# A change to a kernel

A Trainium2 kernel in raw Bass. Each change is traced through the code before it is run; then its result is given, and at the end why.

## The inputs

From the reference program:

~~~python
kernel_name = 'mk_xattn_ffn_d1_seqx_r4_a3f61a'
~~~

The reference program's inputs, by name, type and shape:

~~~text
x: float32 [2, 1024, 256]
ctx_1024: float32 [2, 64, 256]
L0_xattn_Wq: float32 [256, 16, 64]
L0_xattn_Wk: float32 [256, 16, 64]
L0_xattn_Wv: float32 [256, 16, 64]
L0_xattn_Wth1: float32 [16, 16]
L0_xattn_Wth2: float32 [16, 16]
L0_xattn_Wo: float32 [16, 64, 256]
L0_ffn_centroids: float32 [8, 256]
L0_ffn_ln_g: float32 [256]
L0_ffn_ln_b: float32 [256]
L0_ffn_w1: float32 [8, 256, 1024]
L0_ffn_b1: float32 [8, 1024]
L0_ffn_w2: float32 [8, 1024, 256]
L0_ffn_b2: float32 [8, 256]
~~~

## The kernel

This version passes the check below. Parts that the changes do not touch are left out, as marked.

~~~python
import concourse.bass as bass
from concourse import mybir
from contextlib import ExitStack
P = 128
B, Q, C = 2, 1024, 256
K, H, D = 64, 16, 64
T = B * Q // P
CC = C // P
HD = H * D
K8 = 8
KG = K // K8
GROUPS = B * KG
COLS = H * K
E, F = 8, 1024
FC = F // P
CAP = B * Q // E
ST = CAP // P
# ... lines 18 to 33 left out
L_SUM, L_OUT = 256, 384
A_TOT, A_RANK, A_CAND, A_BITS, A_NEG = 256, 288, 336, 338, 340
def build(nc, x, xT, ctxT, wqT, wk, wv, wo, wth1, wth2T, centT, gb, w1, b1, w2, b2, consts, iconsts, digits, out):
# ... lines 37 to 40 left out
    with ExitStack() as top:
        def sb(name, shape, dt=f32, ctx=top):
            return ctx.enter_context(nc.sbuf_tensor(name, shape, dt))
        def sem(name):
            return top.enter_context(nc.semaphore(name))
        pair = [top.enter_context(nc.psum_tensor(f"pair{i}", [P, 1024], f32)) for i in range(4)]
        bank = [pair[i // 2][:, i % 2 * 512:(i % 2 + 1) * 512] for i in range(8)]
# ... lines 48 to 55 left out
        b1s = sb("b1s", [P, E * FC])
# ... lines 57 to 68 left out
        w2p = sb("w2p", [P, 2, 2, FC, C], f32r)
# ... lines 70 to 77 left out
        G = sb("G", [P, GB, ST, 2 * C])
        w2early = G[:, 2:4].rearrange("p b a c -> p (b a c)").rearrange("p (f c) -> p f c", f=FC)
        yF = sb("yF", [P, CC, CAP])
        yT = sb("yT", [P, 2, 2, CC, CAP], f32r)
        hT = sb("hT", [P, 2, FC, CAP])
        hp = sb("hp", [P, 2, FC, CAP], f32r)
        sb("rest_of_factors", [P, 2 * B * CC * COLS + 2 * GROUPS * C - 2 * GB * ST * C - 5 * CC * CAP - 4 * FC * CAP])
# ... lines 85 to 93 left out
        S = sb("S", [P, E, T])
# ... lines 95 to 114 left out
        idx = sb("idx", [P, E, ST], i32)
        xTp = sb("xTp", [P, 2, 2, C], f32r)
        with ExitStack() as prep:
            wrep = sb("wrep", [P, 2, H], f32, prep)
            mix = sb("mix", [P, 2, H, K8], f32, prep)
            AB = sb("AB", [P, 2, CC, GROUPS, H, K8], f32, prep)
# ... lines 121 to 127 left out
            ABT = sb("ABT", [P, 2, GROUPS, C], f32, prep)
        w1s = sb("w1s", [P, 2, CC, F])
        w2s = sb("w2s", [P, 2, FC, C])
# ... lines 131 to 134 left out
            row = sb("row", [P, 2, 2 * C], f32, tiles)
            yTs = sb("yTs", [P, 2, C], f32, tiles)
        w1p = sb("w1p", [P, 2, 2, CC, F], f32r)
        s_in = {n: sem("in_" + n) for n in ("cst", "ctx", "wk", "wv", "wq0", "wq1", "wo", "rep", "small", "x", "xT", "b2", "dig", "w2early")}
        s_consts, s_ones, s_mix = sem("consts_made"), sem("ones_made"), sem("mix_made")
        s_fill, s_evA, s_evD = sem("bank_filled"), sem("filled_copied_act"), sem("filled_copied_dve")
        s_bn1, s_mv1, s_ve1, s_r1 = sem("x_stats"), sem("x_mean_var"), sem("x_var_eps"), sem("x_rstd")
        s_wm, s_wcA, s_wcD = sem("wq_mean"), sem("wq_centred_act"), sem("wq_centred_dve")
        s_xTh, s_xTs = sem("xT_high"), sem("xT_rest")
        s_gc, s_gm, s_cent = sem("gain_centroids"), sem("their_means"), sem("centred_centroids")
        s_lg, s_mx, s_sub, s_exp = sem("logits_made"), sem("max_made"), sem("max_subtracted"), sem("exp_made")
        s_sum, s_rc, s_pn, s_pnD = sem("sum_made"), sem("recip_made"), sem("probs_made"), sem("last_probs_half_made")
        s_pT, s_pTh, s_pTs = sem("probs_transposed"), sem("probsT_high"), sem("probsT_rest")
        s_pv, s_x1, s_bn2, s_mv2 = sem("attn_made"), sem("x1_made"), sem("x1_stats"), sem("x1_mean_var")
        s_ve2 = sem("x1_var_eps")
        s_ln, s_yn, s_res = sem("ln_steps"), sem("yn_made"), sem("residual_made")
        s_row = [sem("row_stored_even"), sem("row_stored_odd")]
        s_yT, s_yTs, s_scp, s_sc = sem("yn_transposed"), sem("ynT_copied"), sem("scores_in_psum"), sem("scores_made")
        r_m, r_tr, r_cnt, r_tot = sem("masked_scores"), sem("scores_spread"), sem("counted"), sem("totals_made")
        r_j, r_int, r_neg, r_bits, r_cand = (sem("r_" + n) for n in ("sum", "sum_int", "neg", "bits", "cand"))
        r_ge, r_inc, r_rank, r_sel = sem("r_ge"), sem("r_inc"), sem("r_rank"), sem("r_sel")
        r_slt, r_slot, r_hl, r_pen1, r_pen, r_mpre = (sem("r_" + n) for n in ("slt", "slot", "hl", "pen1", "pen", "mpre"))
        r_loh, r_hoh, r_htk, r_init = sem("r_loh"), sem("r_hoh"), sem("r_htk"), sem("r_init")
        r_R, r_Rt, r_Rx, r_Rxm = sem("r_R"), sem("r_Rt"), sem("r_Rx"), sem("r_Rxm")
        r_idx = sem("r_idx")
        r_hist, r_hist0, r_first, r_firstj, r_firsts, r_atl = (sem("r_" + n) for n in ("hist", "hist_cleared", "first_totals", "first_sum", "first_state", "at_least"))
        e_w1 = [sem("w1_even"), sem("w1_odd")]
# ... lines 162 to 167 stand in the diff
        e_w2h, e_hh, e_pin, e_pout = sem("w2_high"), sem("hidden_high"), sem("w2_in_psum"), sem("part_split")
        e_o, e_rb, e_fin = sem("expert_out"), sem("residual_bias"), sem("rows_final")
        e_out = [sem(f"rows_scattered{i}") for i in range(GB * ST)]
        block = top.enter_context(nc.Block())
        def wait(eng, s, val):
            if isinstance(val, int) and val <= 0:
                return
            eng.wait_ge(s, val)
        def wait_alone(eng, s, val):
            wait(eng, s, val)
            if not isinstance(val, int):
                eng.nop(nofuse=True)
        def steps(eng, first, loop_from, loop_to, last, step):
            for i in range(first, loop_from):
                step(i, i % 2)
            with eng.Fori(loop_from, loop_to - 1, 2) as i:
                step(i, loop_from % 2)
                step(i + 1, 1 - loop_from % 2)
            for i in range(loop_to, last):
                step(i, i % 2)
        def live(t, n=T):
            return not isinstance(t, int) or 0 <= t < n
        def first_part(e):
            return 2 if e < SPLIT else 4
        def searches(k):
# ... lines 193 to 198 stand in the diff
            return bank[6 + i % 2]
        def par(t, u, lag):
            return (u - lag) % 2
        A_FIRST, A_LOOP, A_LOOP_END, A_LAST = -1, 7, 15, T + 4
        DRAIN = T
        SLOTS = E + 3
        PARTED = E - 2
        PART_ORDER = (tuple((E - 1, "w", n) for n in range(2)) + tuple((E - 2, "h", g) for g in range(FC // 2))
                      + tuple((E - 1, "w", n) for n in range(2, 4)) + tuple((E - 1, "h", g) for g in range(FC // 2)))
        LAST_DOWN = (0, 1, 2, 3, 4, 5, 8, 6, 7, 9, 10, 11, 12, 13, 14, 15)
        W1_PARTS = 4
        SPLIT = E - 2
        def is_last(t):
            return isinstance(t, int) and t == T - 1
        def probs_bank(t, g):
            return bank[g] if is_last(t) else bank[4 + g]
        def attn_bank(t):
            return bank[2] if is_last(t) else bank[6]
        def score_bank(t):
            return bank[3] if is_last(t) else bank[7]
        def normalise(eng, v, first, end):
            p4 = pr[:, v, :].rearrange("p (g i k) -> p g i k", g=KG, i=H)[:, first:end]
            return eng.tensor_tensor(p4, p4, rs[:, v, :].unsqueeze(1).unsqueeze(3).to_broadcast([P, end - first, H, K8]),
                                     ALU.mult)
        def search_bank(k):
            return bank[6 + k % 2]
        def state(k, col):
            return bank[7 - k % 2][:, col:col + 1].bitcast(i32)
# ... lines 227 to 230 left out
        def fill_bank(f):
            return bank[f % 8 if f < MIXED else MIXED_BANK[f - MIXED]]
# ... lines 233 to 244 left out
        def copy_fill(f, copy):
            src = bank[f % 8]
            if f < 4:
                side, g = f // 2, f % 2
                last = copy(kvT[:, side, 4 * g:4 * g + 4, :], src.rearrange("p (j n) -> p j n", j=4),
                            1.0 if side else D ** -0.5)
            elif f < 20:
                side, g = (f - 4) // 8, (f - 4) % 8
                cc, h = g // 4, g % 4 // 2 * 8 + g % 2
                last = copy(AB[:, side, cc, :, h:h + 7:2, :].rearrange("p g h k -> p h g k"),
                            src[:].rearrange("p (h g k) -> p h g k", h=4, g=GROUPS), 1.0)
            else:
                side, g = (f - 20) // 8, (f - 20) % 8
                last = copy(ABT[:, side, 2 * g:2 * g + 2, :], src[:].rearrange("p (g c) -> p g c", g=2), 1.0)
            return last
# ... lines 260 to 265 left out
        def _(sp):
# ... lines 267 to 279 left out
            sp.dma_start(b1s[:], b1).then_inc(s_in["small"], 16)
# ... lines 281 to 284 left out
            for e in range(2):
                sp.dma_start(w1s[:, e], w1[e].rearrange("(c p) f -> p c f", p=P)).then_inc(e_w1[e], 16)
                sp.dma_start(w2s[:, e], w2[e].rearrange("(c p) f -> p c f", p=P)).then_inc(e_w2[e], 16)
# ... lines 288 to 300 left out
            sp.dma_start(w2early, w2[PARTED].rearrange("(c p) f -> p c f", p=P)).then_inc(s_in["w2early"], 16)
            load_w1(2)
            for e in range(2, PARTED):
                v = e % 2
                load_w1(e + 1)
                sp.wait_ge(e_o, ST * (e - 1))
                sp.dma_start(w2s[:, v], w2[e].rearrange("(c p) f -> p c f", p=P)).then_inc(e_w2[v], 16)
            load_w1(E - 1)
            sp.wait_ge(e_o, ST * (E - 3))
            sp.dma_start(w2s[:, 0], w2[E - 1].rearrange("(c p) f -> p c f", p=P)).then_inc(e_w2[0], 16)
        @block.gpsimd
        def _(pool):
# ... lines 313 to 323 left out
            def x_root(h):
                half = slice(h * T // 2, (h + 1) * T // 2)
# ... lines 326 to 347 left out
            def attn(s, u):
                t = s + 1
                if live(t):
# ... lines 351 to 353 left out
                    nc.gpsimd.tensor_tensor(xTp[:, 1, v, :].rearrange("p (c n) -> p c n", c=CC), xTs[:, :, ds(t * P, P)],
                                            xTp[:, 0, v, :].bitcast(f32).rearrange("p (c n) -> p c n", c=CC),
                                            ALU.subtract).then_inc(s_xTs, 1)
# ... lines 357 to 372 left out
            pool.wait_ge(s_rc, T)
            normalise(nc.gpsimd, (T - 1) % 2, KG // 2, KG).then_inc(s_pn, 1)
            for t in range(T - 3, T):
                second_norm(t, t % 2)
            for v in range(2):
                pool.wait_ge(s_row[v], 16 * T // 2)
            pool.wait_ge(s_in["b2"], 16)
            def token_rows(e):
                pool.wait_ge(r_hoh, e + 1)
                if e > 0:
                    pool.wait_ge(r_R, e)
                nc.gpsimd.tensor_tensor(Htk[:], Hoh[:], tok.unsqueeze(2).to_broadcast([P, T, LO]), ALU.mult).then_inc(r_htk, 1)
            def gather(e):
                b = e % GB
                pool.wait_ge(r_idx, e + 1)
                if e == 2:
                    pool.wait_ge(e_w2l, FC // 2)
                for a in range(ST):
                    if e >= GB:
                        pool.wait_ge(e_out[ST * b + a], 16 * (e // GB))
                    pool.indirect_dma_start(
                        out=G[:, b, a, :], out_offset=None, in_=rows_dram,
                        in_offset=bass.IndirectOffsetOnAxis(ap=idx[:, e, a:a + 1], axis=0),
                    ).then_inc(e_g[ST * b + a], 16)
            def w1_rest(e, v, quarter):
                if quarter == 0:
                    pool.wait_ge(e_w1h, e + 1)
# ... lines 400 to 405 stand in the diff
                    nc.gpsimd.tensor_tensor(yT[:, 1, v, c, :], yF[:, c, :], yT[:, 0, v, c, :].bitcast(f32),
                                            ALU.subtract).then_inc(e_yl, 1)
            def bias(e):
                b = e % GB
                for a in range(ST):
                    pool.wait_ge(e_g[ST * b + a], 16 * (e // GB + 1))
                    nc.gpsimd.tensor_tensor(G[:, b, a, C:], G[:, b, a, C:], b2s[:, e, :], ALU.add).then_inc(e_rb, 1)
            def scatter(e):
                b = e % GB
                for a in range(ST):
                    pool.wait_ge(e_fin, ST * e + a + 1)
                    pool.indirect_dma_start(
                        out=out, out_offset=bass.IndirectOffsetOnAxis(ap=idx[:, e, a:a + 1], axis=0),
                        in_=G[:, b, a, C:], in_offset=None).then_inc(e_out[ST * b + a], 16)
            def early_w2_rest(n):
                if n == 0:
                    pool.wait_ge(e_w2e, 1)
                q = slice(2 * n, 2 * n + 2)
                nc.gpsimd.tensor_tensor(w2p[:, 0, 1, q], w2early[:, q], w2p[:, 0, 0, q].bitcast(f32),
                                        ALU.subtract).then_inc(e_w2l, 1)
            for k in range(SLOTS):
                e = k - 1
                if k == 0:
                    for quarter in range(W1_PARTS):
                        w1_rest(0, 0, quarter)
                    early_w2_rest(0)
                if 0 <= e < E:
                    v = e % 2
                    if e < E - 1:
                        token_rows(e)
                        if e > 0:
                            w1_rest(e, v, 0)
                        gather(e)
                        if e == 0:
                            for n in range(1, FC // 2):
                                early_w2_rest(n)
                        if e > 0:
                            for quarter in range(1, W1_PARTS):
                                w1_rest(e, v, quarter)
                    if e == E - 2:
                        token_rows(E - 1)
                    if e < E - 1:
                        y_rest(e, v)
# ... lines 449 to 454 stand in the diff
                if 0 <= k - 3 < E:
                    scatter(k - 3)
            for i in range(GB * ST):
                pool.wait_ge(e_out[i], 16 * E // GB)
        @block.scalar
        def _(act):
            def mixed_high(f):
                act.wait_ge(s_fill, f + 1)
                nc.scalar.activation(mixed(f, 0), fill_bank(f)[:], ACT.Copy).then_inc(s_evA, 1)
            def x_high(t, v):
                nc.scalar.activation(xTp[:, 0, v, :].rearrange("p (c n) -> p c n", c=CC), xTs[:, :, ds(t * P, P)],
                                     ACT.Copy).then_inc(s_xTh, 1)
            def centre(h):
                act.wait_ge(s_wm, 2 * h + 2)
                for j in (4 * h + 2, 4 * h + 3):
                    nc.scalar.activation(wqT_s[:, j, :], wqT_s[:, j, :], ACT.Identity, bias=wneg[:, j:j + 1]).then_inc(s_wcA, 1)
            for f in range(LATE):
                if f == 2:
                    centre(0)
                    centre(1)
                if f == 20:
                    act.wait_ge(s_in["cst"], 16)
                    nc.scalar.activation(exp_r[:], expand, ACT.Copy).then_inc(r_init, 1)
                if f == MIXED + 5:
                    act.wait_ge(s_in["xT"], 16)
                    for t in range(2):
                        x_high(t, t)
                if f >= MIXED:
                    mixed_high(f)
                elif f % 2 == 0:
                    act.wait_ge(s_fill, f + 1)
                    copy_fill(f, lambda to, src, scale: nc.scalar.activation(to, src, ACT.Copy, scale=scale)).then_inc(s_evA, 1)
# ... lines 487 to 489 left out
            def probs_high(t, v, g):
                wait(act, s_pT, 2 * t + g + 1)
                nc.scalar.activation(pT[:, 0, v, g * 512:(g + 1) * 512], probs_bank(t, g)[:], ACT.Copy).then_inc(s_pTh, 1)
            def store_rows(t, v):
# ... lines 494 to 496 left out
                nc.scalar.activation(row[:, v, 0:C], x1[:, v, :], ACT.Identity, scale=sc[:, v, 3:4],
                                     bias=sc[:, v, 5:6]).then_inc(s_yn, 1)
                wait(act, s_ln, 3 * t + 3)
                nc.scalar.activation(row[:, v, C:], x1[:, v, :], ACT.Identity, scale=sc[:, v, 6:7],
                                     bias=sc[:, v, 4:5]).then_inc(s_res, 1)
            def x1T_copy(t, v):
                wait(act, s_yT, t + 1)
                wait(act, s_scp, t - 1)
                nc.scalar.activation(yTs[:, v, :], score_bank(t)[:, 0:C], ACT.Copy).then_inc(s_yTs, 1)
# ... lines 506 to 544 left out
            def w1_high(e, v):
                act.wait_ge(e_w1[v], 16 * (e // 2 + 1))
                if e >= 2:
                    act.wait_ge(e_h, FC // 2 * (e - 1))
                nc.scalar.activation(w1p[:, 0, v], w1s[:, v], ACT.Copy).then_inc(e_w1h, 1)
            def rows(e, v):
                act.wait_ge(e_gT, ST * (e + 1))
                if e > 0:
                    act.wait_ge(e_yD, 1)
                    act.wait_ge(e_yl, CC * e - 1)
                if e >= 2:
                    act.wait_ge(e_h, FC // 2 * (e - 1))
                for to in (yT[:, 0, v], yF):
                    for c in range(CC):
                        nc.scalar.activation(to[:, c, :], bank[0][:, c * CAP:(c + 1) * CAP], ACT.Identity,
                                             scale=gbs[:, 0, c:c + 1], bias=gbs[:, 1, c:c + 1]).then_inc(e_yT, 1)
            def part_free(i):
                act.wait_ge(r_slt, 2 * E)
                if i >= 2:
                    act.wait_ge(e_pout, i - 1)
            def w2_part(e, n):
                act.wait_ge(e_w2[0], 16 * (E // 2))
                q = slice(2 * n, 2 * n + 2)
                nc.scalar.activation(w2p[:, e - PARTED, 0, q], w2s[:, 0, q], ACT.Copy).then_inc(e_w2h, 1)
                i = part(e, "w", n)
                part_free(i)
                nc.scalar.activation(part_bank(i).rearrange("p (f c) -> p f c", f=2), w2s[:, 0, q], ACT.Copy).then_inc(e_pin, 1)
            def hidden(e, v, g):
                act.wait_ge(e_h, FC // 2 * e + g + 1)
                if e >= 2 and g == 0 and not parted(e):
# ... lines 575 to 583 stand in the diff
            act.wait_ge(s_sc, T)
            for v in range(2):
                act.wait_ge(s_row[v], 16 * T // 2)
            for k in range(SLOTS):
                e, u = k - 2, k - 1
                rest = range(first_part(e) // 2, FC // 2) if 0 <= e < E else ()
                for g in rest[:1]:
                    hidden(e, e % 2, g)
                for g in rest[1:]:
# ... lines 593 to 598 stand in the diff
                    nc.scalar.activation(w2p[:, 0, 0], w2early, ACT.Copy).then_inc(e_w2e, 1)
                if 0 <= u < E:
                    rows(u, u % 2)
                    if u == E - 2:
# ... lines 603 to 608 stand in the diff
                        hidden(u, u % 2, g)
        @block.vector
        def _(dve):
            nc.vector.memset(ones_b[:], 1.0).then_inc(s_ones, 1)
            def mixed_rest(f):
                dve.wait_ge(s_evA, MIXED // 2 + f - MIXED + 1)
                nc.vector.tensor_tensor(mixed(f, 1), fill_bank(f)[:], mixed(f, 0).bitcast(f32), ALU.subtract).then_inc(s_evD, 1)
            def centre(h):
                q = slice(4 * h, 4 * h + 4)
                dve.wait_ge(s_in[f"wq{h}"], 16)
                nc.vector.tensor_reduce(wneg[:, q], wqT_s[:, q, :], AX.X, ALU.add).then_inc(s_wm, 1)
                dve.wait_ge(s_wm, 2 * h + 1)
                nc.vector.tensor_scalar(wneg[:, q], wneg[:, q], -1.0 / C, None, ALU.mult).then_inc(s_wm, 1)
                dve.wait_ge(s_wm, 2 * h + 2)
                for j in (4 * h, 4 * h + 1):
                    nc.vector.tensor_scalar(wqT_s[:, j, :], wqT_s[:, j, :], wneg[:, j:j + 1], None, ALU.add).then_inc(s_wcD, 1)
            def x_stats(t):
                dve.wait_ge(s_in["x"], 16)
                nc.vector.bn_stats(bst[:, t, :], xs[:, t, :]).then_inc(s_bn1, 1)
            def x_variance(h):
                for t in range(h * T // 2, (h + 1) * T // 2):
                    dve.wait_ge(s_bn1, t + 1)
                    nc.vector.bn_aggr(mv1[:, t, :], bst[:, t, :]).then_inc(s_mv1, 1)
                dve.wait_ge(s_mv1, (h + 1) * T // 2)
                half = slice(h * T // 2, (h + 1) * T // 2)
                nc.vector.tensor_scalar(r1[:, half], mv1[:, half, 1], EPS, None, ALU.add).then_inc(s_ve1, 1)
            for f in range(LATE):
                if f >= MIXED:
                    mixed_rest(f)
                elif f % 2 == 1:
                    dve.wait_ge(s_fill, f + 1)
                    copy_fill(f, lambda to, src, scale: nc.vector.tensor_scalar(to, src, scale, None, ALU.mult)).then_inc(s_evD, 1)
# ... lines 641 to 688 left out
            def probs_rest(t, v, g):
                q = slice(g * 512, (g + 1) * 512)
                wait(dve, s_pTh, 2 * t + g + 1)
                nc.vector.tensor_tensor(pT[:, 1, v, q], probs_bank(t, g)[:], pT[:, 0, v, q].bitcast(f32),
                                        ALU.subtract).then_inc(s_pTs, 1)
            def attn(s, u):
# ... lines 695 to 722 left out
                if live(t):
# ... lines 724 to 729 left out
                    nc.vector.tensor_tensor(pr[:, v, :].rearrange("p (g i k) -> p g i k", i=H, k=K8),
                                            pair[v][:].rearrange("p (g i k) -> p g i k", i=H, k=K8),
                                            mx[:, v, :].unsqueeze(1).unsqueeze(3).to_broadcast([P, KG, H, K8]),
                                            ALU.subtract).then_inc(s_sub, 1)
# ... lines 734 to 745 left out
                if isinstance(s, int) and s == 2:
                    dve.wait_ge(s_gm, 2)
                    for c in range(CC):
                        nc.vector.tensor_tensor(gcent[:, c, :], gcen0[:, c, :], bank[7][:, C:C + E],
                                                ALU.subtract).then_inc(s_cent, 1)
                    nc.vector.tensor_copy(bcent[:], bank[7][:, C + E:C + 2 * E]).then_inc(s_cent, 1)
# ... lines 752 to 787 left out
            nc.vector.memset(bank[3][:, V_ONE:V_ONE + 2 * T], 1.0).then_inc(r_init, 1)
            nc.vector.memset(bank[3][:, V_PEN:V_PEN + T], 0.0).then_inc(r_init, 1)
            ones_v, pen, Mpre = bank[3][:, V_ONE:V_ONE + 2 * T], bank[3][:, V_PEN:V_PEN + T], bank[3][:, V_MPRE:V_MPRE + T]
            slt_v, slot = bank[3][:, V_SLT:V_SLT + T], bank[3][:, V_SLOT:V_SLOT + T].bitcast(i32)
            shl = [bank[3][:, V_SHL + h * T:V_SHL + (h + 1) * T].bitcast(i32) for h in range(2)]
            Mt = M[:, 0, :]
            def first_two():
                dve.wait_ge(r_first, 1)
                nc.vector.scalar_tensor_tensor(ok1[:], bank[5][:, 0:FIRST], float(CAP), dig[:, 1, :],
# ... lines 797 to 820 left out
            def narrow(k, r):
                n = ROUNDS * k + r - DIRECT
                dve.wait_ge(r_tot, n + 1)
                nc.vector.scalar_tensor_tensor(ok[:], search_bank(k)[:, A_TOT:A_TOT + NT], float(CAP), step_w[:, r, :],
# ... lines 825 to 842 left out
            def final(e, a):
                b = e % GB
                dve.wait_ge(e_o, ST * e + a + 1)
                dve.wait_ge(e_rb, ST * e + a + 1)
                nc.vector.tensor_tensor(G[:, b, a, C:], bank[4 + a][:, 0:C], G[:, b, a, C:], ALU.add).then_inc(e_fin, 1)
            def select(k):
# ... lines 849 to 870 left out
                nc.vector.scalar_tensor_tensor(SEL[:], rank[:, T:], float(CAP), GE[:, T:], ALU.is_lt, ALU.mult).then_inc(r_sel, 1)
# ... lines 872 to 883 left out
                dve.wait_ge(r_slot, k + 1)
                nc.vector.tensor_scalar(shl[1], slot, 4, None, ALU.arith_shift_right).then_inc(r_hl, 1)
                nc.vector.tensor_scalar(shl[0], slot, 15, None, ALU.bitwise_and).then_inc(r_hl, 1)
            def one_hot(k, half, to, s):
                if k > 0:
                    dve.wait_ge(r_R, k)
                dve.wait_ge(r_hl, 2 * k + 2)
                nc.vector.tensor_tensor(to[:], iota.unsqueeze(1).to_broadcast([P, T, LO]),
                                        shl[half].unsqueeze(2).to_broadcast([P, T, LO]), ALU.is_equal).then_inc(s, 1)
            def lists_out(k):
                dve.wait_ge(r_R, k + 1)
                nc.vector.tensor_tensor(Rt[:], bank[3][:, L_SUM:L_SUM + P], same_tile, ALU.mult).then_inc(r_Rt, 1)
            def indices(k):
                dve.wait_ge(r_Rx, k + 1)
                nc.vector.tensor_tensor(Rx[:], bank[3][:, L_OUT:L_OUT + P].rearrange("p (t h) -> p t h", t=LT),
                                        smask.unsqueeze(1).to_broadcast([P, LT, LO]), ALU.mult).then_inc(r_Rxm, 1)
                dve.wait_ge(r_Rxm, k + 1)
                with nc.allow_low_precision(reason="whole numbers below 2048"):
                    nc.vector.tensor_reduce(idx[:, k, :], Rx[:].rearrange("p t (a b) -> p a t b", a=ST), AX.XY,
                                            ALU.add).then_inc(r_idx, 1)
            def w2_rest(e, n):
                i, q = part(e, "w", n), slice(2 * n, 2 * n + 2)
                dve.wait_ge(e_w2h, n + 1)
                dve.wait_ge(e_pin, n + 1)
                nc.vector.tensor_tensor(w2p[:, e - PARTED, 1, q], part_bank(i).rearrange("p (f c) -> p f c", f=2),
                                        w2p[:, e - PARTED, 0, q].bitcast(f32), ALU.subtract).then_inc(e_pout, 1)
            def hidden_split(e, g):
# ... lines 911 to 917 stand in the diff
                nc.vector.tensor_tensor(hp[:, 1, q], src, hp[:, 0, q].bitcast(f32), ALU.subtract).then_inc(e_pout, 1)
            def first_rows_rest():
                c = CC - 1
                dve.wait_ge(e_yT, CC + c + 1)
                nc.vector.tensor_tensor(yT[:, 1, 0, c, :], yF[:, c, :], yT[:, 0, 0, c, :].bitcast(f32),
                                        ALU.subtract).then_inc(e_yD, 1)
            def last_rows_rest():
                e, v = E - 1, (E - 1) % 2
                for c in range(CC):
# ... lines 927 to 932 stand in the diff
                one_hot(u, 1, Hoh, r_hoh)
            nc.vector.tensor_copy(M[:], S[:, 0, :].unsqueeze(1).to_broadcast([P, NT, T])).then_inc(r_m, 1)
            dve.wait_ge(r_init, 3)
            first_two()
            for k in range(SLOTS):
                u = k - 1
                if 0 <= u < E - 1:
                    lists(u)
                for r in range(ROUNDS):
                    counted = searches(k) and not (k == 0 and r < DIRECT)
                    if k == 1 and r == 1:
                        lists_out(u)
                    if counted:
                        compare(k, r)
                        if r > 0:
                            turn(k, r)
                    if k > 1 and r == 1 and u < E - 1:
                        lists_out(u)
                    if r == 0 and 0 <= u < E - 1:
                        one_hot(u, 0, Loh, r_loh)
                    if r == 1 and 0 <= u < E - 1:
                        indices(u)
                    if r == 0 and k - 2 == E - 1:
                        final(k - 3, 1)
                    if r == 0 and PARTED <= k - 2 < E:
                        hidden_split(k - 2, 2)
# ... lines 959 to 964 stand in the diff
                        one_hot(k, 0, Loh, r_loh)
                    if r == 4 and u == E - 1:
                        last_rows_rest()
                        w2_rest(u, 2)
                        w2_rest(u, 3)
                    if r == 5 and 0 <= k - 2 < E and not searches(k):
                        final(k - 2, 0)
                    if counted:
                        narrow(k, r)
                if u == 0:
                    first_rows_rest()
                if searches(k):
                    select(k)
                if u == E - 2:
                    lists_out(E - 1)
                    w2_rest(E - 1, 0)
                    w2_rest(E - 1, 1)
                    indices(E - 1)
                    hidden_split(u, 0)
                    hidden_split(u, 1)
                if u == E - 1:
                    hidden_split(u, 0)
                    hidden_split(u, 1)
        @block.tensor
        def _(pe):
            def mm(out_, l, r, start, stop):
                return nc.tensor.matmul(out_, l, r, start=start, stop=stop)
            def mm3(out_, l, r, start, stop):
                mm(out_, l(0), r(0), start, False)
                mm(out_, l(0), r(1), False, False)
                return mm(out_, l(1), r(0), False, stop)
            pe.wait_ge(s_ones, 1)
            for _ in range(WARM):
                mm(bank[7][:], ones_b[:, 0:P], ones_b[:], True, True)
            pe.wait_ge(s_in["ctx"], 16)
            f = 0
            for w, name in ((wk_s, "wk"), (wv_s, "wv")):
                pe.wait_ge(s_in[name], 16)
                for g in range(2):
                    for j in range(4):
                        for c in range(CC):
                            last = mm(bank[f][:, j * P:(j + 1) * P], w[:, c, (4 * g + j) * P:(4 * g + j + 1) * P],
                                      ctx_s[:, c, :], c == 0, c == CC - 1)
                    last.then_inc(s_fill, 1)
                    f += 1
            for side, w in enumerate((wqT_s, wo_s)):
# ... lines 1011 to 1013 left out
                for c in range(CC):
                    if f >= 8:
                        wait_copied(pe, f - 5)
                    for m in range(HD // P):
# ... lines 1018 to 1020 left out
                        for o in range(2):
                            q = slice(o * D, (o + 1) * D)
                            last = mm(bank[(f + m // 4 * 2 + o) % 8][:, m % 4 * P:(m % 4 + 1) * P],
                                      w[q, m, c * P:(c + 1) * P], kvT[q, side, m, :], True, True)
                    last.then_inc(s_fill, 4)
                    f += 4
            pe.wait_ge(s_in["cst"], 16)
            for side in range(2):
                for g in range(8):
                    wait_copied(pe, max(f - 8, 11 + 8 * side))
                    for h in range(2):
                        for c in range(CC):
                            last = nc.tensor.transpose(bank[f % 8][:, h * C + c * P:h * C + (c + 1) * P],
                                                       AB[:, side, c, 2 * g + h, :, :].rearrange("p h k -> p (h k)"), ident)
                    last.then_inc(s_fill, 1)
                    f += 1
            pe.wait_ge(s_mix, 4)
            def mixed_fill(f):
# ... lines 1039 to 1041 left out
                if side == 0:
                    for j in range(4):
                        k, c = g // 4 * KG + g % 2 * 4 + j, g % 4 // 2
                        last = mm(fill_bank(f)[:, j * P:(j + 1) * P], ABT[:, 0, k, c * P:(c + 1) * P], mix_s, True, True)
                else:
                    for j in range(2):
                        last = mm(fill_bank(f)[:, j * C:(j + 1) * C], mix_s, ABT[:, 1, 2 * g + j, :], True, True)
                last.then_inc(s_fill, 1)
            for f in range(MIXED, LATE):
                mixed_fill(f)
            def probs_transposed(t, v, g):
                for j in range(4):
                    q = (4 * g + j) * P
                    last = nc.tensor.transpose(probs_bank(t, g)[:, j * P:(j + 1) * P], pr[:, v, q:q + P], ident)
                last.then_inc(s_pT, 1)
            def x1_transposed(t, v):
# ... lines 1058 to 1063 left out
                for c in range(CC):
                    last = nc.tensor.transpose(score_bank(t)[:, c * P:(c + 1) * P], x1[:, v, c * P:(c + 1) * P], ident)
                last.then_inc(s_yT, 1)
            def scores(t, v):
                wait(pe, s_yTs, t + 1)
                for c in range(CC):
                    last = mm(score_bank(t)[:, C:C + E], yTs[:, v, c * P:(c + 1) * P], gcent[:, c, :], c == 0, c == CC - 1)
                last.then_inc(s_scp, 1)
# ... lines 1072 to 1078 left out
            def attn_rest(t, v):
                for g in range(KG):
                    wait(pe, s_pTs, 2 * t + g // 4 + 1)
                    last = mm(attn_bank(t)[:, 0:C], pT[:, 1, v, g * P:(g + 1) * P], factor(t, 0, g), False, g == KG - 1)
                last.then_inc(s_pv, 1)
            def logits(t, v, g):
                for c in range(CC):
                    last = mm3(bank[2 * v + g][:], lambda i: xTp[:, i, v, c * P:(c + 1) * P],
                               lambda i: Am[:, i, ds(t // (T // B), 1), c, g * 512:(g + 1) * 512].rearrange(
                                   "p b n -> p (b n)"), c == 0, c == CC - 1)
                if g == 1:
                    last.then_inc(s_lg, 1)
            def attn(s, u):
# ... lines 1092 to 1121 left out
                if isinstance(s, int) and s == 2:
# ... lines 1123 to 1125 left out
                    for c in range(CC):
                        last = mm(bank[7][:, C:C + E], inv_c[:], gcen0[:, c, :], c == 0, c == CC - 1)
                    last.then_inc(s_gm, 1)
                    for c in range(CC):
                        last = mm(bank[7][:, C + E:C + 2 * E], gbs[:, 1, c:c + 1].to_broadcast([P, P]), cent[:, c, :],
                                  c == 0, c == CC - 1)
                    last.then_inc(s_gm, 1)
# ... lines 1133 to 1164 left out
            def keep_busy(n=BUSY):
                for _ in range(n):
                    mm(bank[1][:], ones_b[:, 0:P], ones_b[:], True, True)
            keep_busy(2 * BUSY)
            pe.wait_ge(s_sc, T)
            def spread_scores(k):
                pe.wait_ge(r_m, k + 1)
                for j in range(T2):
                    col = M[:].rearrange("p n (s j) -> p j (n s)", j=T2)[:, j, :]
                    last = nc.tensor.transpose(search_bank(k)[:, j * P:(j + 1) * P], col, ident)
                last.then_inc(r_tr, 1)
            def first_totals():
                pe.wait_ge(r_hist, T)
                mm(bank[5][:, 0:FIRST], ones_b[:, 0:P], hist[:], True, True).then_inc(r_first, 1)
            def total(k, r):
                pe.wait_ge(r_cnt, ROUNDS * k + r - DIRECT + 1)
                mm(search_bank(k)[:, A_TOT:A_TOT + NT], cntb[:].to_broadcast([P, P]), oh_b[:], True, True).then_inc(r_tot, 1)
            def ranks(k):
                rank = search_bank(k)[:, A_RANK:A_RANK + 2 * T]
                pe.wait_ge(r_ge, 2 * k + 2)
                mm(rank, tri_b[:], GE[:], True, False)
                pe.wait_ge(r_inc, k + 1)
                mm(rank, ones_b[:, 0:P], INC[:], False, True).then_inc(r_rank, 1)
            def tokens(k):
                pe.wait_ge(r_htk, k + 1)
                pe.wait_ge(r_loh, k + 1)
                for h in range(T // LT):
                    own = slice(h * LT, (h + 1) * LT)
                    last = mm(bank[3][:, L_SUM:L_SUM + P], Loh[:, own, :].rearrange("p t n -> p (t n)"),
                              Htk[:, own, :].rearrange("p t n -> p (t n)"), h == 0, h == T // LT - 1)
                last.then_inc(r_R, 1)
            def spread(k):
                pe.wait_ge(r_Rt, k + 1)
                mm(bank[3][:, L_OUT:L_OUT + P], exp_r[:], Rt[:], True, True).then_inc(r_Rx, 1)
            def rows(e, a):
# ... lines 1200 to 1205 stand in the diff
                                               G[:, b, a, c * P:(c + 1) * P], ident)
                last.then_inc(e_gT, 1)
            def up_bank(f):
                return bank[1 + f // 2 % 2][:, f % 2 * CAP:(f % 2 + 1) * CAP]
            def up_free(e, f):
                g = f // 2
                if f % 2 == 0:
                    if g >= 2:
                        pe.wait_ge(e_hs, FC * e + 2 * (g - 1))
                    elif e > 0:
                        pe.wait_ge(e_hs, FC * (e - 1) + 2 * (g + 3))
            def up_rounded(e, f):
                if f == 0:
                    pe.wait_ge(e_w1l, W1_PARTS * (e + 1))
                up_free(e, f)
                v, q = e % 2, slice(f * P, (f + 1) * P)
                for c in range(CC):
                    pe.wait_ge(e_yT, 4 * e + c + 1)
                    for i in range(2):
                        mm(up_bank(f), w1p[:, i, v, c, q], yT[:, 0, v, c, :], c == 0 and i == 0, False)
            def up_rest(e, f):
                v, q = e % 2, slice(f * P, (f + 1) * P)
                for c in range(CC):
                    if e == 0 and c == CC - 1:
                        pe.wait_ge(e_yD, 1)
                    elif e == E - 1:
                        pe.wait_ge(e_yD, 1 + c + 1)
                    else:
                        pe.wait_ge(e_yl, CC * e + c + (1 if e == 0 else 0))
                    mm(up_bank(f), w1p[:, 0, v, c, q], yT[:, 1, v, c, :], False, c == CC - 1)
            def up(e, f):
                if f == 0:
                    up_rounded(e, f)
                    up_rest(e, f)
                    return
                v, q = e % 2, slice(f * P, (f + 1) * P)
                up_free(e, f)
                for c in range(CC):
                    last = mm3(up_bank(f), lambda i: w1p[:, i, v, c, q], lambda i: yT[:, i, v, c, :], c == 0, c == CC - 1)
                if f % 2 == 1:
                    last.then_inc(e_h, 1)
            def down(e, n):
                if e == E - 1:
                    n = LAST_DOWN[n]
                v, a, f = e % 2, n // FC, n % FC
                if n == 0 and not parted(e):
                    pe.wait_ge(e_w2[v], 16 * (e // 2 + 1))
                if n == 0 and e == PARTED:
                    pe.wait_ge(e_w2l, FC // 2)
                if f == 0 and e > 0:
                    pe.wait_ge(e_fin, ST * (e - 1) + a + 1)
                if a == 0:
                    if parted(e):
# ... lines 1259 to 1265 stand in the diff
                    last = mm(bank[4 + a][:, 0:C], hT[:, v, f, a * P:(a + 1) * P], w2s[:, v, f, :], f == 0, f == FC - 1)
                if f == FC - 1:
                    last.then_inc(e_o, 1)
            UP_FIRST = {4: {8: (0, 2), 9: (2, 4)}}
            UP_REST = {2: {0: (2, 4), 1: (4, 6), 2: (6, 8)}, 4: {0: (4, 6), 1: (6, 8)}}
            DOWN = {2: {2: (0, 1), 3: (1, 4), 4: (4, 7), 5: (7, 9), 6: (9, 11), 7: (11, 14), 8: (14, 16)},
                    4: {2: (0, 3), 3: (3, 6), 4: (6, 9), 5: (9, 12), 6: (12, 14), 7: (14, 16)}}
            UP_LATE = {9: (0, 2)}
            UP_REST_0, UP_LATE_1 = {0: (4, 5), 1: (5, 7), 2: (7, 8)}, {8: (0, 1), 9: (1, 2)}
            DOWN_0 = {2: (0, 2), 3: (2, 5), 4: (5, 8), 5: (8, 10), 6: (10, 12), 7: (12, 15), 8: (15, 16)}
            def expert_part(k, gap):
                e = k - 2
                if 0 <= e < E:
                    rest, downs = (UP_REST[first_part(e)], DOWN[first_part(e)]) if e > 0 else (UP_REST_0, DOWN_0)
                    for f in range(*rest.get(gap, (0, 0))):
                        if e == 0:
                            list_of_tokens(k, gap, 1 - f % 2)
                        up(e, f)
                        if e > 0:
                            list_of_tokens(k, gap, f % 2)
                    for n in range(*downs.get(gap, (0, 0))):
                        down(e, n)
                u = k - 1
                if 0 < u < E:
                    first = UP_FIRST[4] if u >= SPLIT else UP_LATE if u > 1 else UP_LATE_1
                    for f in range(*first.get(gap, (0, 0))):
                        up(u, f)
# ... lines 1293 to 1348 left out
def kernel(**inputs):
# ... lines 1350 to 1389 left out
    arrays = {
# ... lines 1391 to 1402 left out
        "b1": a["L0_ffn_b1"].reshape(E * FC, P).T,
# ... lines 1404 to 1417 left out
~~~

## The check

Each version is built for the chip and then run in the instruction-level simulator with its race detector on. The run must end, and the outputs must be finite and agree with the reference within bounds. A version can fail by a data race, a semaphore race, a deadlock, NaN or inf, wrong values, a read of memory that it has not written, or a refusal by the build. The simulator fills memory that was never written with NaN and refuses most reads of bytes that still belong to an earlier tile.

## Change 1, to the kernel above

~~~diff
--- before.py
+++ after.py
@@ -162,6 +162,7 @@
         e_w1h, e_w1l = sem("w1_high"), sem("w1_rest")
         e_w2 = [sem("w2_even"), sem("w2_odd")]
         e_g = [sem(f"gathered{i}") for i in range(GB * ST)]
+        e_qh, e_ql, e_hq, e_hl = sem("w2_pair_high"), sem("w2_pair_rest"), sem("hidden_pair_high"), sem("hidden_pair_rest")
         e_yD = sem("first_rows_rest_dve")
         e_gT, e_yT, e_yl, e_h, e_hs = sem("rows_transposed"), sem("rowsT_copied"), sem("rowsT_rest"), sem("hidden_in_psum"), sem("hidden_made")
         e_w2e, e_w2l = sem("early_w2_high"), sem("early_w2_rest")
@@ -193,6 +194,15 @@
             return 0 <= k < E - 1
         def parted(e):
             return e >= PARTED
+        SPLIT_PAIRS = ((1, 2), (2, 2), (3, 2), (4, 2), (5, 2))
+        def split_pair(e, g):
+            return (e, g) in SPLIT_PAIRS
+        def pairs_of(e):
+            return [g for g in range(FC // 2) if split_pair(e, g)]
+        def pair_number(e, g):
+            return SPLIT_PAIRS.index((e, g)) + 1
+        def pair_place(e, g):
+            return slice(4 + e % 2 * 2, 4 + e % 2 * 2 + 2)
         def part(e, kind, n):
             return PART_ORDER.index((e, kind, n))
         def part_bank(i):
@@ -400,6 +410,11 @@
                 c, half = quarter // 2, slice(quarter % 2 * F // 2, (quarter % 2 + 1) * F // 2)
                 nc.gpsimd.tensor_tensor(w1p[:, 1, v, c, half], w1s[:, v, c, half], w1p[:, 0, v, c, half].bitcast(f32),
                                         ALU.subtract).then_inc(e_w1l, 1)
+            def w2_pair_rest(e, v, g):
+                q = pair_place(e, g)
+                pool.wait_ge(e_qh, pair_number(e, g))
+                nc.gpsimd.tensor_tensor(w2p[:, 1, 1, q], w2s[:, v, 2 * g:2 * g + 2], w2p[:, 1, 0, q].bitcast(f32),
+                                        ALU.subtract).then_inc(e_ql, 1)
             def y_rest(e, v):
                 for c in range(CC if e > 0 else 1):
                     pool.wait_ge(e_yT, 4 * e + CC + c + 1)
@@ -449,6 +464,8 @@
                     if e == E - 2:
                         gather(E - 1)
                     bias(e)
+                    for g in pairs_of(e):
+                        w2_pair_rest(e, v, g)
                     if e == E - 2:
                         for quarter in range(W1_PARTS):
                             w1_rest(E - 1, (E - 1) % 2, quarter)
@@ -575,9 +592,19 @@
                     act.wait_ge(e_o, ST * (e - 1))
                 if parted(e):
                     part_free(part(e, "h", g))
+                if split_pair(e, g):
+                    if pair_number(e, g) > 1:
+                        act.wait_ge(e_hl, pair_number(e, g) - 1)
+                    for h in range(2):
+                        f = 2 * g + h
+                        nc.scalar.activation(hp[:, 0, pair_place(e, g).start + h, :], bank[1 + g % 2][:, h * CAP:(h + 1) * CAP],
+                                             ACT.Gelu_apprx_tanh,
+                                             bias=b1s[:, e * FC + f:e * FC + f + 1]).then_inc(e_hq, 1)
                 for h in range(2):
                     f = 2 * g + h
                     to = part_bank(part(e, "h", g))[:, h * CAP:(h + 1) * CAP] if parted(e) else hT[:, v, f, :]
+                    if split_pair(e, g):
+                        to = bank[0][:, h * CAP:(h + 1) * CAP]
                     nc.scalar.activation(to, bank[1 + g % 2][:, h * CAP:(h + 1) * CAP], ACT.Gelu_apprx_tanh,
                                          bias=b1s[:, e * FC + f:e * FC + f + 1]).then_inc(e_hs, 1)
             act.wait_ge(s_in["small"], 64)
@@ -593,6 +620,10 @@
                     hidden(e, e % 2, g)
                 if k < E:
                     w1_high(k, k % 2)
+                for g in pairs_of(u):
+                    act.wait_ge(e_w2[u % 2], 16 * (u // 2 + 1))
+                    nc.scalar.activation(w2p[:, 1, 0, pair_place(u, g)], w2s[:, u % 2, 2 * g:2 * g + 2],
+                                         ACT.Copy).then_inc(e_qh, 1)
                 if k == 0:
                     nc.scalar.activation(mv2[:, 0, 0:1], wneg[:, 0:1], ACT.Gelu_apprx_tanh)
                     act.wait_ge(s_in["w2early"], 16)
@@ -603,6 +634,7 @@
                         w2_part(E - 1, 0)
                         w2_part(E - 1, 1)
                     if u == E - 1:
+                        act.wait_ge(e_o, ST * PARTED)
                         w2_part(u, 2)
                         w2_part(u, 3)
                     for g in range(first_part(u) // 2):
@@ -911,7 +943,7 @@
                 i, q = part(e, "h", g), slice(2 * g, 2 * g + 2)
                 src = part_bank(i).rearrange("p (f t) -> p f t", f=2)
                 dve.wait_ge(e_hs, FC * e + 2 * g + 2)
-                if e > PARTED:
+                if e > PARTED or g >= 2:
                     dve.wait_ge(e_o, ST * e)
                 nc.vector.tensor_copy(hp[:, 0, q], src).then_inc(e_hh, 1)
                 dve.wait_ge(e_hh, FC // 2 * (e - PARTED) + g + 1)
@@ -927,6 +959,12 @@
                     dve.wait_ge(e_yT, 4 * e + CC + c + 1)
                     nc.vector.tensor_tensor(yT[:, 1, v, c, :], yF[:, c, :], yT[:, 0, v, c, :].bitcast(f32),
                                             ALU.subtract).then_inc(e_yD, 1)
+            def pair_rest(e, g):
+                q = pair_place(e, g)
+                dve.wait_ge(e_hs, FC * e + 2 * g + 2)
+                dve.wait_ge(e_hq, 2 * pair_number(e, g))
+                nc.vector.tensor_tensor(hp[:, 1, q, :], bank[0].rearrange("p (f t) -> p f t", f=2), hp[:, 0, q, :].bitcast(f32),
+                                        ALU.subtract).then_inc(e_hl, 1)
             def lists(u):
                 slots(u)
                 halves(u)
@@ -959,6 +997,8 @@
                         hidden_split(k - 2, 3)
                     if r == 2 and 0 <= k - 3 < E and k - 2 != E - 1:
                         final(k - 3, 1)
+                    if r == 3 and split_pair(k - 2, 2):
+                        pair_rest(k - 2, 2)
                     if r == 3 and k == E - 1:
                         select(k)
                         lists(k)
@@ -1200,6 +1240,8 @@
                 b = e % GB
                 if e > 0 and a == 0:
                     pe.wait_ge(e_yT, 4 * e)
+                    if split_pair(e - 1, 2):
+                        pe.wait_ge(e_hl, pair_number(e - 1, 2))
                 pe.wait_ge(e_g[ST * b + a], 16 * (e // GB + 1))
                 for c in range(CC):
                     last = nc.tensor.transpose(bank[0][:, c * CAP + a * P:c * CAP + (a + 1) * P],
@@ -1259,7 +1301,14 @@
                         pe.wait_ge(e_pout, part(e, "h", f // 2) + 1)
                     else:
                         pe.wait_ge(e_hs, FC * e + f + 1)
-                if parted(e):
+                if split_pair(e, f // 2):
+                    g = f // 2
+                    q = pair_place(e, g).start + f % 2
+                    pe.wait_ge(e_ql, pair_number(e, g))
+                    pe.wait_ge(e_hl, pair_number(e, g))
+                    last = mm3(bank[4 + a][:, 0:C], lambda i: hp[:, i, q, a * P:(a + 1) * P], lambda i: w2p[:, 1, i, q, :],
+                               False, f == FC - 1)
+                elif parted(e):
                     last = mm3(bank[4 + a][:, 0:C], lambda i: hp[:, i, f, a * P:(a + 1) * P],
                                lambda i: w2p[:, e - PARTED, i, f, :], f == 0, f == FC - 1)
                 else:
~~~

### Trace

1. The diff, hunk by hunk.
   - Semaphores: adds e_qh, e_ql, e_hq, e_hl.
   - Helpers: the pairs are (1,2) to (5,2), numbered 1 to 5. pair_place gives slots 6:8 for odd e and 4:6 for even e.
   - Pool: w2_pair_rest writes w2p[:, 1, 1, q] after bias(e).
   - ACT hidden: for a split pair, a Gelu into hp[:, 0, q] (e_hq), then a Gelu into bank[0] instead of hT (e_hs).
   - ACT slot loop: copies w2s[:, u%2, 4:6] to w2p[:, 1, 0, q] (e_qh).
   - ACT: waits e_o ≥ 12 before w2_part(7, 2) and w2_part(7, 3).
   - DVE hidden_split: waits e_o also for g ≥ 2.
   - DVE pair_rest: writes hp[:, 1, q] from bank[0], called at r == 3.
   - PE rows: waits e_hl before the transposes into bank[0].
   - PE down: mm3 on the pair slots, start False.

2. Constants. T = 16, CAP = 256, ST = 2, FC = 8, E = 8, PARTED = SPLIT = 6. The pair holds f = 4 and 5. bank[0] takes 2 × 256 fp32 = 512 columns, exactly one bank. All five experts have first_part 2, so hidden(e, 1..3) run in ACT slot e+2, while rows(e) and hidden(e, 0) run in slot e+1.

3. Operands. ACT writes fp32 to PSUM, a 4-byte dtype. DVE pair_rest has one PSUM and one SBUF input, and the PSUM skill page allows one tensor input from PSUM. Pool touches only w2s and w2p in SBUF. Shapes are [P, 2, 256] against bank[0] as (f t), and [P, 2, C] for the weights. Nothing here is illegal. No buffer is added; four more semaphores stay below the 256 on the core, of which some are reserved, on a count of the printed names.

4. Can bank[0] be overwritten while in use? For e = 1: PE rows(1) transposes, then ACT rows(1) waits `e_gT` ≥ 4 and reads bank[0] in slot 2. ACT hidden(1, 2) writes it in slot 3, after its wait `e_h` ≥ 7, which PE raises only behind its own wait `e_hs` ≥ 10 on ACT work later than that read. The DVE read waits `e_hs` ≥ 8+6 = 14 and `e_hq` ≥ 2. PE rows(2) waits e_yT ≥ 8 and e_hl ≥ 1, so its write follows the DVE read. Middle, e = 3: rows(4) waits e_hl ≥ 3. Last, e = 5: rows(6) waits e_hl ≥ 5, and rows(7) has e_yT ≥ 28. rows with a = 1 follows a = 0 on PE, and rows(1) needs no e_hl because expert 0 has no pair. Every reader and writer of the bank is ordered.

5. hp slot reuse. Expert 3 writes slots 6:8, last read by down(1, 4), (1, 5), (1, 12), (1, 13). hidden(3, 0) on ACT had waited `e_o, ST * (e - 1)` = 4, which means experts 0 and 1 are done. hidden(3, 2) comes later on the same engine. Expert 2 needs e_o 2, expert 5 needs 8. DVE writes hp[:, 1, q] only after e_hq, so it inherits that order. Initially hp lies in the former factor area; ACT had waited s_sc ≥ 16 before its slot loop, as it did for hT.

6. Does the parted phase clobber slots 4:8? hidden_split(6, 2) and (6, 3) write them. The changed condition waits e_o ≥ 12, so experts 0 to 5 are finished. hidden_split(6, 0) and (6, 1) use slots 0:4, which no pair uses. For e = 7 the wait is 14. This closes on the diff's own line.

7. w2p[:, 1] is also expert 7's weight area. w2_part(7, 0) and (7, 1) write slots 0:4, disjoint from the pairs. w2_part(7, 2) and (7, 3) write 4:8 after the new e_o ≥ 12. Among pairs, ACT for u = 3 waits e_w2[1] ≥ 32; that load was issued after SP waited e_o ≥ 4, so down(1) has read slots 6:8. For u = 4 it is e_w2[0] ≥ 48, behind e_o ≥ 6. Pool's write waits e_qh. Earlier allocations of that memory are in left-out lines.

8. Can SP reload w2s under the new reads? The load of expert e+2 waits e_o ≥ ST*(e+1). PE reached that only after `e_ql` ≥ pair_number, which follows Pool's read and ACT's copy. For expert 7 into slot 0, e_o ≥ 10 covers pair (4, 2). For e_w2[0] the increments arrive as 16, 32, 48, 64 with loads ordered by e_o, so a wait of 48 cannot mix two loads.

9. Counts. e_hs still rises 2 per hidden, 8 per expert. e_hq rises 2 per pair, matching `2 * pair_number`. e_qh, e_ql and e_hl rise 1 per pair, in order of e on one engine each. e_hs comes after both Gelu reads of bank[1] in ACT's FIFO, so PE's reuse of the up bank remains covered.

10. Deadlock through the Pool and ACT waits? In slot e+1 ACT waits for w2 load e, which needs e_o for experts up to e-2, finished in PE slot e. SP's load_w1(e+1) precedes that load, and the w1 work of expert e-1 is in slots no later than e. Pool's w2_pair_rest(e) comes after y_rest(e), which already needed ACT rows(e), and ACT puts the pair copy before rows(e). No back edge appears.

11. Deadlock through DVE r == 3? pair_rest(e, 2) in slot e+2 needs hidden(e, 2), fed by up(e, 4..5) at PE gap 1. DVE must first pass narrow(k, 2), so total(k, 2) must precede PE's wait. The first down on the pair is n = 4 at gap 4. The interleaving of gaps, totals and rows is left out. The rows transposes need the gather made from indices at DVE r == 1, and their consumer up(u, 0) is at gap 8 or 9, so a late place fits. In slot 7 no search is counted, and pair_rest precedes select(7), needing only gap 1. The printed lines give no cycle.

12. Do the late e_o waits cycle? ACT slot 8 waits e_o ≥ 12, produced by PE slot 7 gap 8. down(5, 8) needs e_fin ≥ 10 from final(4, 1), DVE slot 7 r == 2. hidden_split(6, 2) is in DVE slot 8. All producers lie earlier.

13. Values. down(e, 4) starts False in bank[4+a], because f = 0 of that expert started the group, and f = 5 does not stop it. Slot q = start + f % 2 matches ACT's h and the weight's 2g+h. hT[4:6] is unwritten but no longer read for these experts. The three-product form is the one already used for parted experts.

14. Weighing. The riskiest new access is the use of bank[0] as scratch between two experts' transposes; `pe.wait_ge(e_hl, pair_number(e - 1, 2))` closes it. The reuse of slots 4:8 at the tail is closed by both new e_o waits. What remains is the unseen place of PE rows among the gaps and possible aliasing of w2p. The forecast is a pass.

Verdict before the run: it passes the check (chance of passing: 86 in 100).

### Result

The version passed the check.

## Why change 1 passed

A near version failed with a data race:

~~~text
PsumBankConflict: PSUM bank conflict (core 0): DVE READ(pair0) and the earlier Activation WRITE(pair0) both use PSUM bank 0, partitions 0-31, and nothing orders them: the earlier instruction is Activation instruction #181 and engine DVE is only synchronized with Activation instructions through #180.
Prior Instruction I-1080 : ACT Activation out=[dt.float32@pair0_set+256:[[1024, 128], [1, 256]]] in=[dt.float32@pair0_set+768:[[1024, 128], [1, 256]], dt.float32@b1s_set+13:[[64, 128], [1, 1]], 1, 0] func=ActivationFunctionType.Gelu_apprx_tanh  update:S[hidden_made]++1
[cut]
~~~

From that version to this one:

~~~diff
--- before.py
+++ after.py
@@ -595,5 +595,5 @@
                 if split_pair(e, g):
                     if pair_number(e, g) > 1:
-                        act.wait_ge(e_hl, 2 * (pair_number(e, g) - 1))
+                        act.wait_ge(e_hl, pair_number(e, g) - 1)
                     for h in range(2):
                         f = 2 * g + h
@@ -961,10 +961,9 @@
                                             ALU.subtract).then_inc(e_yD, 1)
             def pair_rest(e, g):
-                for h in range(2):
-                    q = pair_place(e, g).start + h
-                    dve.wait_ge(e_hs, FC * e + 2 * g + h + 1)
-                    dve.wait_ge(e_hq, 2 * pair_number(e, g) + h - 1)
-                    nc.vector.tensor_tensor(hp[:, 1, q, :], bank[0][:, h * CAP:(h + 1) * CAP], hp[:, 0, q, :].bitcast(f32),
-                                            ALU.subtract).then_inc(e_hl, 1)
+                q = pair_place(e, g)
+                dve.wait_ge(e_hs, FC * e + 2 * g + 2)
+                dve.wait_ge(e_hq, 2 * pair_number(e, g))
+                nc.vector.tensor_tensor(hp[:, 1, q, :], bank[0].rearrange("p (f t) -> p f t", f=2), hp[:, 0, q, :].bitcast(f32),
+                                        ALU.subtract).then_inc(e_hl, 1)
             def lists(u):
                 slots(u)
@@ -1243,5 +1242,5 @@
                     pe.wait_ge(e_yT, 4 * e)
                     if split_pair(e - 1, 2):
-                        pe.wait_ge(e_hl, 2 * pair_number(e - 1, 2))
+                        pe.wait_ge(e_hl, pair_number(e - 1, 2))
                 pe.wait_ge(e_g[ST * b + a], 16 * (e // GB + 1))
                 for c in range(CC):
@@ -1307,5 +1306,5 @@
                     q = pair_place(e, g).start + f % 2
                     pe.wait_ge(e_ql, pair_number(e, g))
-                    pe.wait_ge(e_hl, 2 * pair_number(e, g) + f % 2 - 1)
+                    pe.wait_ge(e_hl, pair_number(e, g))
                     last = mm3(bank[4 + a][:, 0:C], lambda i: hp[:, i, q, a * P:(a + 1) * P], lambda i: w2p[:, 1, i, q, :],
                                False, f == FC - 1)
~~~

The likeliest break was DVE reading `bank[0]` while ACT still filled it. ACT writes the bank in two instructions, columns 0 to 255 and then 256 to 511, each adding 1 to e_hs. For expert 1, g = 2, these bring e_hs to 13 and 14. `dve.wait_ge(e_hs, FC * e + 2 * g + 2)` waits for 14, so both writes are complete before the single DVE read.

The near version looped over halves with `dve.wait_ge(e_hs, FC * e + 2 * g + h + 1)`, which is 13 for h = 0. The message names the ACT write I-1080 to pair0+256 with bias b1s+13, that is expert 1, f = 5. DVE was synchronized only through the ACT instruction before it. The DVE instruction is cut from the message; likely it is the read of half 0. The columns are disjoint, but the bank is shared.

The deciding rule is that engines must be ordered per PSUM bank and quadrant, not per address. The message reports exactly that, and the PSUM skill page states it too: the collision is measured for ScalarE against VectorE on one bank and quadrant, disjoint columns included. On the other side, `pe.wait_ge(e_hl, pair_number(e - 1, 2))` holds the next transposes until DVE has read.

On a chip. No chip run of this version is shown, and a pass in the simulator leaves that open.

The trace in hindsight. Step 4 decided it: it counted `e_hs` ≥ 14 before the DVE read and e_hl before PE's next write to `bank[0]`. It did not say why 14 matters and 13 would not do, namely that the second ACT write shares the bank with the first half. Step 11 rested on the left-out interleaving of rows, totals and gaps, and steps 7 and 14 left possible aliasing of w2p to unprinted lines. The simulator pass settles both for the simulator: the run ended, and no race was reported.

To carry over. When one engine fills a PSUM bank with two instructions on the same quadrants and another engine reads it, check that even a read of the first half waits for the last write to that bank, or that the later write waits for the read, because disjoint columns do not separate the engines.
